# A change to a kernel

A Trainium2 kernel in raw Bass for eight cores. Each change is traced through the code before it is run; then its result is given, and at the end why.

## The inputs

From the reference program:

~~~python
kernel_name = 'mk_decoder_postln_d2_seqx_r8_21abf2'
~~~

The reference program's inputs, by name, type and shape, before any split over the cores:

~~~text
x: float32 [2, 512, 128]
ctx_768: float32 [2, 77, 96]
mask_1x1xSxS2_bk0: bool [1, 1, 512, 77]
L0_attn_ln_g: float32 [128]
L0_attn_ln_b: float32 [128]
L0_attn_Wq: float32 [128, 128]
L0_attn_bq: float32 [128]
L0_attn_Wk: float32 [128, 128]
L0_attn_bk: float32 [128]
L0_attn_Wv: float32 [128, 128]
L0_attn_bv: float32 [128]
L0_attn_Wo: float32 [128, 128]
L0_attn_bo: float32 [128]
L0_xattn_ln_gamma: float32 [128]
L0_xattn_ln_beta: float32 [128]
L0_xattn_Wq: float32 [128, 1024]
L0_xattn_Wkv: float32 [96, 2048]
L0_xattn_Wo: float32 [1024, 128]
L0_xattn_bo: float32 [128]
L0_ffn_shared_w1: float32 [512, 128]
L0_ffn_shared_b1: float32 [512]
L0_ffn_shared_w2: float32 [128, 512]
L0_ffn_shared_b2: float32 [128]
L0_ffn_router_w: float32 [8, 128]
L0_ffn_router_b: float32 [8]
L0_ffn_spec_w1: float32 [8, 512, 128]
L0_ffn_spec_b1: float32 [8, 512]
L0_ffn_spec_w2: float32 [8, 128, 512]
L0_ffn_spec_b2: float32 [8, 128]
L1_attn_ln_w: float32 [128]
L1_attn_ln_b: float32 [128]
L1_attn_Wq: float32 [128, 128]
L1_attn_Wk: float32 [128, 128]
L1_attn_Wv: float32 [128, 256]
L1_attn_Wb: float32 [128, 4]
L1_attn_o_norm_w: float32 [64]
L1_attn_Wo: float32 [256, 128]
L1_xattn_Wq: float32 [128, 128]
L1_xattn_bq: float32 [128]
L1_xattn_Wk: float32 [96, 128]
L1_xattn_bk: float32 [128]
L1_xattn_Wv: float32 [96, 128]
L1_xattn_bv: float32 [128]
L1_xattn_Wo: float32 [128, 128]
L1_xattn_bo: float32 [128]
L1_xattn_ln_gamma: float32 [128]
L1_xattn_ln_beta: float32 [128]
L1_ffn_gate_w: float32 [8, 128]
L1_ffn_expert_gate: float32 [8, 352, 128]
L1_ffn_expert_up: float32 [8, 352, 128]
L1_ffn_expert_down: float32 [8, 128, 352]
L1_ffn_shared_gate: float32 [352, 128]
L1_ffn_shared_up: float32 [352, 128]
L1_ffn_shared_down: float32 [128, 352]
~~~

## The kernel

This version passes the check below. Parts that the changes do not touch are left out, as marked.

~~~python
import numpy as np
import concourse.bass as bass
from concourse import mybir
from contextlib import ExitStack
FP = mybir.dt.float32
U32 = mybir.dt.uint32
I32 = mybir.dt.int32
U8 = mybir.dt.uint8
F16 = mybir.dt.float16
BF16 = mybir.dt.bfloat16
ALU = mybir.AluOpType
ACT = mybir.ActivationFunctionType
AX = mybir.AxisListType
CORES = 8
P = 128
B, S, D = 2, 512, 128
HT = S // P
OT = HT - 1
# ... lines 19 to 25 left out
E = 8
# ... lines 27 to 32 left out
GH, GK, GV = 4, 32, 64
CH = 32
HB = CH // 2
CT = P // CH
NC = S // CH
NM = HT * GH
# ... lines 39 to 48 left out
W = (28, 2, 4, 14, 8, 22, 4, 1, 18, 3, 3, 20, 12, 3, 26, 3, 0, 8, 12, 0, 3, 2, 4, 4, 3)
XS, WS, HS = 2.0 ** 10, 2.0 ** 6, 2.0 ** 4
# ... lines 51 to 71 left out
def program(nc, a):
    ctx = ExitStack()
    with ctx:
        def sb(name, shape, dt=FP):
            return ctx.enter_context(nc.sbuf_tensor(name, shape, dt))
        def sem(name):
            return ctx.enter_context(nc.semaphore(name))
        ps = ctx.enter_context(nc.psum_tensor("ps", [P, 8, 512], FP))
        ident = sb("ident", [P, P])
        tabs = sb("tabs", [P, TTOT])
        cols = sb("cols", [P, len(COLS)])
        valid = sb("valid", [P, HT])
        rows = sb("rows", [P, RTOT])
        spread = sb("spread", [CTX, EK * P])
        ctxT = sb("ctxT", [CD, CTX])
# ... lines 87 to 92 stand in the diff
        wxo = wx[:, 3 * XI:4 * XI].rearrange("p (c d) -> p c d", c=8)
        cwf = sb("cwf", [P, NE * 2 * F0])
        cw = cwf[:, :].bitcast(F16).rearrange("p (s e f) -> p s e f", s=2, e=NE)
        fb1 = sb("fb1", [P, NE, C0])
# ... lines 97 to 106 left out
        def col(n):
            return cols[:, COLS.index(n):COLS.index(n) + 1]
# ... lines 109 to 116 left out
        sm = sb("sm", [P, 512])
# ... lines 118 to 137 left out
        FROOM = NE * FW
        FSLOTS = 5
        ARENA = FROOM + 8064 + FSLOTS * FW
        arena = sb("arena", [P, ARENA])
        cut = Carve(arena, 0, ARENA)
        a_oth, a_zo, a_xdT = cut(HT, D), cut(HT, D), cut(S)
        a_q, a_prod, a_th, a_o = cut(S), cut(S), cut(S), cut(S)
        a_v = a_prod
        a_end = cut.at
        cut = Carve(arena, 0, ARENA)
# ... lines 148 to 157 left out
        cut = Carve(arena, FROOM, ARENA)
        hp = cut(2 * 2 * C0 * 512 // 2).bitcast(F16).rearrange("p (a s c n) -> p a s c n", a=2, s=2, n=512)
        cut = Carve(arena, FROOM, ARENA)
        d_raw = cut(KQ, GH * GK)
        d_kq = d_raw.rearrange("p t (h k) -> p t h k", h=GH)
        d_vb = arena[:, cut.at:cut.at + HT * GH * 96].rearrange("p (t n) -> p t n", t=HT)
        d_v = cut(HT, GH, GV)
        cut(HT * GH * (96 - GV))
        d_r = cut(HT, GH, GV + GK)
        d_u = cut(HT, GH, GV)
        d_sq = d_u.rearrange("p t h w -> p (t h w)")[:, 0:KQ * GH * GK].rearrange("p (t n) -> p t n", t=KQ)
        d_w = cut(HT, GH * GK)
        d_S = cut(NC, GV)
        d_P = cut(GH, CH)
        d_o = d_r.rearrange("p t h w -> p (t h w)")[:, 0:GH * GV]
        d_osq = d_r.rearrange("p t h w -> p (t h w)")[:, GH * GV:2 * GH * GV]
        d_end = cut.at
        assert max(b_end, d_end) <= ARENA - FSLOTS * FW
        f_stage = Carve(arena, ARENA - FSLOTS * FW, ARENA)(FSLOTS, FW)
# ... lines 177 to 186 stand in the diff
        inv_back = inv_a.rearrange("p (j a m) -> p a m j", a=2, m=NM)
        d_T = wx[:, 0:3 * S].rearrange("p (w n) -> p w n", w=3)
        d_wT = wx[:, 3 * S:3 * S + P]
        d_g = flat[:, 0:HT * GH * 96].rearrange("p (t n) -> p t n", t=HT)
        d_L = flat[:, 2048:2048 + NM * CH].rearrange("p (m j) -> p m j", j=CH)
        d_oT = wx[:, 3 * S + P:3 * S + 3 * P].rearrange("p (w n) -> p w n", w=2)
# ... lines 193 to 202 left out
        def s(name):
            if name not in sems:
                sems[name] = sem(name)
            return sems[name]
# ... lines 207 to 242 left out
        A, AD, X, F, G, EX, H = range(7)
# ... lines 244 to 259 left out
        def c_high_done(eng, e):
            eng.wait_ge(s("c_whigh"), HIGH_ORDER.index(e) + 1)
# ... lines 262 to 276 left out
        B_MAX, B_SUM, B_RS = 0, 208, 448
        RTILES = (HT, 1)
        def r_l(which):
            return sm[:, 64:64 + RTILES[which] * E].rearrange("p (t e) -> p t e", e=E)
        def r_e(which):
            return sm[:, 160:160 + RTILES[which] * E].rearrange("p (t e) -> p t e", e=E)
        beta = sm[:, 128:128 + NM]
        half_of = sm[:, 480:482]
        d_pair = sm[:, 192:224].rearrange("p (a h t) -> p a h t", a=2, h=GH)
        d_row = sm[:, 224:256]
        d_gate, d_gate_v = sm[:, 256:256 + NM], sm[:, 272:272 + NM]
        k_sq, k_inv, k_root = (rt[:, k, 0:NM] for k in range(3))
# ... lines 289 to 295 stand in the diff
        @block.sync
        def _(sp):
            for name, dst, src in LOADS:
                sp.dma_start(dst, src).then_inc(s("in_" + name), 16)
# ... lines 300 to 314 left out
            sp.dma_start(a["out"], res[:, OT, :]).then_inc(s("stored"), 16)
            sp.wait_ge(s("stored"), 16)
        @block.gpsimd
        def _(pool):
# ... lines 319 to 324 left out
            def root(n, v, y, rows=P):
                pool.wait_ge(s("v_ready"), roots[0] + 1)
                roots[0] += 1
                nc.gpsimd.tensor_tensor(y, v, minus_half[0:rows, 0:1].to_broadcast([rows, n]), ALU.pow).then_inc(
# ... lines 329 to 333 left out
            def c_scale(e):
                c_high_done(pool, e)
                stage = c_stage[e]
                nc.gpsimd.tensor_tensor(stage, stage, wscale[:, 0:1].to_broadcast([P, 2 * F0]), ALU.mult).then_inc(
                    s("c_scaled"), 1)
            def c_low_part(e):
                pool.wait_ge(s("c_scaled"), e - BY_DVE + 1)
                nc.gpsimd.tensor_tensor(cw[:, 1, e, :], c_stage[e], cw[:, 0, e, :],
                                        ALU.subtract).then_inc(s("c_split_pool"), 1)
# ... lines 343 to 355 left out
            nc.gpsimd.tensor_tensor(k_root, k_sq, minus_half[:, 0:1].to_broadcast([P, NM]), ALU.pow).then_inc(
# ... lines 357 to 364 left out
            nc.gpsimd.tensor_tensor(d_r[:, :, :, 0:GV], d_v, gates(d_gate_v, GV), ALU.mult).then_inc(s("d_r"), 1)
# ... lines 366 to 370 left out
            nc.gpsimd.tensor_tensor(wdo[:, :, :], wdo[:, :, :],
                                    col("d_on").unsqueeze(1).to_broadcast([P, 2, 128]), ALU.mult).then_inc(
# ... lines 373 to 383 left out
            for e in range(BY_DVE_F, NE):
                pool.wait_ge(s("f_scaled"), e - BY_DVE_F + 1)
                nc.gpsimd.tensor_tensor(fw[:, 1, e, :], f_stage[:, e % FSLOTS, :], fw[:, 0, e, :],
                                        ALU.subtract).then_inc(s("f_split_pool"), 1)
# ... lines 388 to 390 left out
            for g in range(NE - 1):
                pool.wait_ge(s("f_high"), g + 1)
                nc.gpsimd.tensor_tensor(f_hp[:, g % FS, 1], f_hid[:, g % FS], f_hp[:, g % FS, 0],
                                        ALU.subtract).then_inc(s("f_low"), 1)
            root(1, V_ONE, Y_ONE)
        @block.scalar
        def _(act):
# ... lines 398 to 406 left out
            def high_c(e):
                act.wait_ge(s("in_stage%d" % e), 16)
                nc.scalar.activation(cw[:, 0, e, :], c_stage[e], ACT.Copy, scale=WS).then_inc(
                    s("c_whigh"), 1)
            def high_f(e):
                act.wait_ge(s("in_stage%d" % (len(c_stage) - FSLOTS + e % FSLOTS)), 16 * (e // FSLOTS + 2))
                nc.scalar.activation(fw[:, 0, e, :], f_stage[:, e % FSLOTS, :], ACT.Copy, scale=WS).then_inc(
                    s("f_whigh"), 1)
            def scale_f(e):
                act.wait_ge(s("f_whigh"), e + 1)
                stage = f_stage[:, e % FSLOTS, :]
                nc.scalar.activation(stage, stage, ACT.Copy, scale=WS).then_inc(s("f_scaled"), 1)
# ... lines 419 to 424 left out
            turn(AD, "a_g", None, a_xdT)
            act.wait_ge(s("a_q_ps"), 1)
            nc.scalar.activation(a_q, ps[:, 0, :], ACT.Identity, bias=col("a_bq")).then_inc(s("a_q"), 1)
# ... lines 428 to 434 stand in the diff
                for k in range(2):
                    q = slice(XD * k, XD * k + XD)
                    ins = nc.scalar.activation(
                        b_kT[q, 4 * g:4 * g + 4, k, :],
                        ps[q, 6 + g, 0:4 * CTX].rearrange("p (c n) -> p c n", c=4), ACT.Copy)
                ins.then_inc(s("b_fold"), 1)
            for g in range(2):
                act.wait_ge(s("b_fold_ps"), B_FOLD["qT"] + g + 1)
                nc.scalar.activation(b_qT[:, 4 * g:4 * g + 4, :], ps[:, g, :].rearrange("p (c n) -> p c n", c=4),
                                     ACT.Copy).then_inc(s("b_fold"), 1)
            high_c(0)
            for g in range(2):
                act.wait_ge(s("b_fold_ps"), B_FOLD["vT"] + g + 1)
                for k in range(2):
                    q = slice(XD * k, XD * k + XD)
# ... lines 450 to 453 left out
            def b_keys(g):
# ... lines 455 to 457 left out
                nc.scalar.activation(b_z[:, o:o + n], ps[:, g, 0:n], ACT.Copy, scale=XD ** -0.5).then_inc(s("b_fold"), 1)
            def b_out_values(g):
                n = min(4, XK - 4 * g)
                act.wait_ge(s("b_fold_ps"), B_FOLD["vo"] + g + 1)
                nc.scalar.activation(b_vo[:, 4 * g:4 * g + n, :],
                                     ps[:, (3, 5, 4)[g], 0:P * n].rearrange("p (c n) -> p c n", c=n),
                                     ACT.Copy).then_inc(s("b_fold"), 1)
# ... lines 465 to 467 left out
            def b_exp(u):
                act.wait_ge(s("b_max"), u + 1)
                for j in range(UH):
                    ins = nc.scalar.activation(unit(u)[:, j, :], score_ps(u)[:, j // UC, j % UC, :], ACT.Exp,
                                               bias=per_head(u, B_MAX)[:, j:j + 1])
# ... lines 473 to 476 left out
            for i in range(NI):
                u = i - LAG
                t = u // 2
                if 0 <= u < UNITS:
                    for k0, k1 in ([(0, 4)] if u % 2 == 0 else [(8, XK)]):
                        act.wait_ge(s("b_turn_ps"), 3 * t + (1 if k0 == 0 else 3))
                        nc.scalar.activation(b_pT[:, k0:k1, :],
                                             ps[:, 4, 0:P * (k1 - k0)].rearrange("p (c n) -> p c n", n=P),
                                             ACT.Copy).then_inc(s("b_pT_act"), 1)
# ... lines 486 to 492 left out
            def split_x(which, w, dst):
                use = (F, H)[which]
                act.wait_ge(s("turned"), use + 1)
                nc.scalar.activation(dst[:, 0, :], ps[:, TURN_BANK[use], 0:w], ACT.Copy, scale=XS).then_inc(
# ... lines 497 to 503 left out
            for g in range(NE):
                if g >= 2:
                    act.wait_ge(s("c_y"), g - 1)
                for c in range(C0 + 1):
                    if c < C0:
# ... lines 509 to 511 left out
                        nc.scalar.activation(hid[:, g % 2, c, :], ps[:, c, :], ACT.Gelu_apprx_tanh,
                                             bias=fb1[:, g, c:c + 1], scale=1.0 / (XS * WS)).then_inc(s("c_h"), 1)
                    if c >= 1:
                        act.wait_ge(s("c_h"), C0 * g + c)
                        nc.scalar.activation(hp[:, g % 2, 0, c - 1, :], hid[:, g % 2, c - 1, :], ACT.Copy,
                                             scale=HS).then_inc(s("c_high"), 1)
                if g == 0:
                    act.wait_ge(s("r_gap"), 1)
                    r_gap = sm[:, 300:300 + HT]
                    nc.scalar.activation(r_gap, r_gap, ACT.Tanh, scale=0.5).then_inc(s("r_tanh"), 1)
                if g == 1:
                    act.wait_ge(s("c_combT_ps"), 1)
                    nc.scalar.activation(combT[:, :], ps[0:E, 6, :], ACT.Copy, scale=WS * HS).then_inc(
# ... lines 525 to 532 left out
            for b in range(2):
                act.wait_ge(s("d_k_ps"), b + 1)
                nc.scalar.activation(d_raw[:, 2 * b:2 * b + 2, :], keys[:, b, :, 0:GH * GK], ACT.Silu).then_inc(
                    s("d_silu"), 1)
            nc.scalar.activation(beta.rearrange("p (b t h) -> p b t h", b=2, t=2), keys[:, :, :, GH * GK:KB], ACT.Tanh,
                                 scale=0.5).then_inc(s("d_tanh"), 1)
            act.wait_ge(s("d_turn_ps"), 2)
            nc.scalar.activation(d_T[:, 0, 2 * P:S], ps[:, 6, 0:2 * P], ACT.Copy).then_inc(s("d_turn"), 1)
# ... lines 541 to 543 left out
            nc.scalar.activation(d_sq[:, HT, :], d_raw[:, HT, :], ACT.Square).then_inc(s("d_qsq"), 1)
            act.wait_ge(s("d_turn_ps"), 3)
            nc.scalar.activation(d_T[:, 2, P * OT:S], ps[:, 7, 3 * P:S], ACT.Copy).then_inc(s("d_turn"), 1)
            act.wait_ge(s("d_ab"), 1)
            need(act, "tabs")
            nc.scalar.activation(d_L.rearrange("p (h t) i -> p h t i", h=GH)[:, :, :, HB:CH],
                                 ps[:, 0:GH, :].rearrange("p h (t j) -> p h t j", t=HT)[:, :, :, HB:CH],
                                 ACT.Copy, scale=tab("low16")[:, CH - 1:CH]).then_inc(s("d_lower"), 1)
# ... lines 552 to 555 left out
            nc.scalar.activation(d_P, ps[:, 0:GH, P * OT + 2 * CH:P * OT + 3 * CH], ACT.Copy).then_inc(s("d_pt"), 1)
            act.wait_ge(s("e_side_ps"), 1)
            nc.scalar.activation(e_k1[:, :], ps[:, 7, 256:256 + CTX], ACT.Copy).then_inc(s("e_side"), 1)
            for n, (k0, k1) in enumerate(VG):
                act.wait_ge(s("e_side_ps"), n + 2)
                nc.scalar.activation(e_vb[:, k0:k1, :],
                                     ps[:, 4 + n % 2, 0:144 * (k1 - k0)].rearrange("p (k n) -> p k n", n=144),
                                     ACT.Copy).then_inc(s("e_side"), 1)
            for e in (4, 5, 6):
                high_f(e)
                scale_f(e)
            act.wait_ge(s("d_inv"), 1)
            nc.scalar.activation(d_X[:, :, HB:CH], inv_back[:, 1], ACT.Copy, scale=half_of[:, 1:2]).then_inc(
# ... lines 569 to 598 stand in the diff
            nc.scalar.activation(z[:, 0, :], ps[:, 1, 0:P], ACT.Square, accum_out=rt[:, 0, 48:49]).then_inc(s("e_qsq"), 1)
            act.wait_ge(s("e_q_ps"), 1)
            nc.scalar.activation(e_q, ps[:, 2, 0:P], ACT.Copy).then_inc(s("e_q"), 1)
            for k in range(0, EK, 4):
# ... lines 603 to 608 left out
            nc.scalar.activation(e_oT, ps[:, 7, 0:P], ACT.Copy).then_inc(s("e_oT"), 1)
            split_x(1, P, f_xs)
            def f_high(g):
# ... lines 612 to 614 left out
                nc.scalar.activation(f_hp[:, g % FS, 0], f_hid[:, g % FS], ACT.Copy).then_inc(s("f_high"), 1)
            for g in range(NE):
                if g >= FS:
                    act.wait_ge(s("f_low"), g - FS + 1)
                act.wait_ge(s("f_gate_ps"), g + 1)
# ... lines 620 to 626 stand in the diff
            f_high(NE - 1)
        @block.vector
        def _(dve):
            done = [0]
            def link(ins, between=None):
                done[0] += 1
                ins.then_inc(s("dve_chain"), 1)
                at = done[0]
                if between:
                    between()
                dve.wait_ge(s("dve_chain"), at)
# ... lines 638 to 691 left out
            def norm_own(tell=True):
# ... lines 693 to 695 left out
                return apply(pre, res, y, OT, HT, tell=tell)
# ... lines 697 to 705 left out
            def rowb(n, k):
                return row(n).unsqueeze(1).to_broadcast([P, k, ROFF[n][1]])
            def shift(bank):
                L, Ex, m = r_l(1), r_e(1), sm[:, 300:301]
                dve.wait_ge(s("r_logit"), 2)
# ... lines 711 to 717 stand in the diff
                top = r_top(n)
                for t in range(n):
                    ins = nc.vector.max(top[:, t, :], L[:, t, :])
                link(ins)
            def which_ones(n, L, between=None):
                top, at = r_top(n), sm[:, 352:352 + n * E].rearrange("p (t e) -> p t e", e=E)
# ... lines 724 to 726 left out
                link(nc.vector.tensor_copy(at, idx[:, 0:n, :]))
                return at
            def place(which, at):
                n = RTILES[which]
                top = r_top(n)
                iota = tab("iota").unsqueeze(1).to_broadcast([P, n, E])
# ... lines 733 to 741 left out
            r_gap = sm[:, 300:300 + HT]
            def gap(bank):
# ... lines 744 to 748 left out
                nc.vector.tensor_tensor(r_gap, top[:, :, 0], top[:, :, 1], ALU.subtract).then_inc(s("r_gap"), 1)
            def route_by_gap():
                at = which_ones(HT, r_l(0))
# ... lines 752 to 756 left out
            def route(eps, beside):
# ... lines 758 to 762 left out
                at = which_ones(1, L, beside[0])
# ... lines 764 to 788 left out
            link(apply(a_oth, a_zo, y[:, HT:2 * HT], at=HT))
            dve.wait_ge(s("z_ready"), HT)
            nc.vector.tensor_tensor(a_zo, z[:, :, :], a_zo, ALU.subtract).then_inc(s("z_ready"), HT)
            dve.wait_ge(s("a_q"), 1)
            dve.wait_ge(s("a_kd_ps"), 1)
            nc.vector.tensor_tensor(a_prod, a_q, ps[:, 1, :], ALU.mult).then_inc(s("a_prod"), 1)
            need(dve, "rows0")
            nc.vector.scalar_tensor_tensor(pre[:, :, :], res[:, :, :], 2.0, rowb("a_bo", HT), ALU.mult, ALU.add)
# ... lines 797 to 803 stand in the diff
            nc.vector.tensor_copy(ident_b[:, :], ident[:, :])
            nc.vector.tensor_scalar(mask_b[:, :, :], mask_b[:, :, :], 1.0, 1e30, ALU.subtract, ALU.mult).then_inc(
                s("b_mask"), 1)
            dve.wait_ge(s("a_y"), 1)
# ... lines 808 to 812 left out
            def split_c(e):
                c_high_done(dve, e)
                nc.vector.scalar_tensor_tensor(cw[:, 1, e, :], c_stage[e], WS, cw[:, 0, e, :], ALU.mult,
                                               ALU.subtract).then_inc(s("c_split"), 1)
# ... lines 817 to 850 left out
            def low_x(which, w, dst):
                dve.wait_ge(s("x_high"), which + 1)
                nc.vector.scalar_tensor_tensor(dst[:, 1, :], ps[:, TURN_BANK[(F, H)[which]], 0:w], XS, dst[:, 0, :],
                                               ALU.mult, ALU.subtract).then_inc(s("x_low"), 1)
# ... lines 855 to 863 left out
            def c_low(g):
                for c in range(C0):
                    dve.wait_ge(s("c_high"), C0 * g + c + 1)
                    nc.vector.scalar_tensor_tensor(hp[:, g % 2, 1, c, :], hid[:, g % 2, c, :], HS,
                                                   hp[:, g % 2, 0, c, :], ALU.mult,
                                                   ALU.subtract).then_inc(s("c_low"), 1)
            def split_f(e):
                dve.wait_ge(s("f_whigh"), e + 1)
                nc.vector.scalar_tensor_tensor(fw[:, 1, e, :], f_stage[:, e % FSLOTS, :], WS, fw[:, 0, e, :], ALU.mult,
                                               ALU.subtract).then_inc(s("f_split"), 1)
# ... lines 874 to 881 left out
                roots[0] += 1
            def e_keys_scaled():
                dve.wait_ge(s("v_root"), 1)
# ... lines 885 to 890 stand in the diff
                dve.wait_ge(s("c_y"), g + 1)
                gather(g, 4 + g % 2, range(HT), 1.0 / (WS * HS)).then_inc(s("c_acc"), 1)
                dve.wait_ge(s("c_acc"), g + 1)
# ... lines 894 to 897 left out
                if g in F_BESIDE_C:
                    split_f(F_BESIDE_C.index(g))
# ... lines 900 to 945 left out
            def at(room, off, *dims):
# ... lines 947 to 950 left out
            for sz in (2, 4, 8):
                g, step = HB // (2 * sz), 2 * sz * (CH + 1)
                parts = 2 if sz == 8 else 1
                w = sz // parts
                for second in range(2):
                    todo, off = [], 0
                    for p0 in range(0, sz, w):
                        if second:
                            ni, nk, nj = w, sz, p0 + w
                            left = "x", sz * (CH + 1) + CH * p0, CH, 0, 1, step
                            right = "t", 0, 0, 1, sz, sz * sz
                            out = at("x", sz * CH + CH * p0, (step, g), (CH, ni), (1, nk))
                        else:
                            ni, nk, nj = sz, w, sz - p0
                            left = "a", sz * CH + p0, CH, 0, 1, step
                            right = "x", (CH + 1) * p0, 0, 1, CH, step
# ... lines 967 to 979 left out
                    for out, prod in todo:
                        ins = nc.vector.tensor_reduce(out, prod, AX.X, ALU.add, negate=bool(second))
                    link(ins)
            nc.vector.transpose(inv_a, at("x", 0, (CH, HB), (0, 2), (1, HB))).then_inc(s("d_inv"), 1)
            dve.wait_ge(s("d_inv"), 1)
            nc.vector.tensor_scalar(d_X[:, :, 0:HB], inv_back[:, 0], half_of[:, 0:1], None, ALU.mult).then_inc(
# ... lines 986 to 988 left out
            nc.vector.tensor_tensor(d_Xb.rearrange("p (h t) i -> p h t i", h=GH),
                                    d_X.rearrange("p (h t) i -> p h t i", h=GH),
                                    d_gate.rearrange("p (t h) -> p h t", t=HT).unsqueeze(3).to_broadcast(
                                        [P, GH, HT, CH]), ALU.mult).then_inc(s("d_gated"), 1)
            dve.wait_ge(s("d_qsq"), 1)
            link(nc.vector.tensor_reduce(q_sq, d_sq[:, HT, :].rearrange("p (h k) -> p h k", k=GK), AX.X, ALU.add))
# ... lines 995 to 1028 stand in the diff
            dve.wait_ge(s("d_y"), 1)
            for h in range(GH):
                link(nc.vector.scalar_tensor_tensor(pre[:, OT, :], ps[:, Y_HEAD[h % 2], P * (h // 2):P * (h // 2) + P],
                                                    yy[:, h:h + 1], pre[:, OT, :], ALU.mult, ALU.add))
# ... lines 1033 to 1037 left out
            nc.vector.tensor_tensor(pre[:, OT, :], qp, row("e_bo"), ALU.add).then_inc(s("e_base"), 1)
            link(nc.vector.tensor_tensor(res[:, OT, :], res[:, OT, :], row("e_b"), ALU.add))
# ... lines 1040 to 1042 left out
            nc.vector.tensor_tensor(e_o.rearrange("p (h d) -> p h d", h=EH),
                                    ps[:, 6, 0:128].rearrange("p (h d) -> p h d", h=EH),
                                    den.unsqueeze(2).to_broadcast([P, EH, D // EH]), ALU.mult).then_inc(s("e_o"), 1)
# ... lines 1046 to 1057 left out
            def f_acc(g):
                dve.wait_ge(s("f_y"), g + 1)
                gather(g, 6 + g % 2, (OT,), 1.0 / (WS * HS)).then_inc(s("f_acc"), 1)
# ... lines 1061 to 1075 left out
            nc.vector.tensor_tensor(f_hp[:, last, 1], f_hid[:, last], f_hp[:, last, 0],
                                    ALU.subtract).then_inc(s("f_last"), 1)
# ... lines 1078 to 1081 left out
        def _(pe):
# ... lines 1083 to 1088 left out
            def keep_warm(n, bank, w=512, at=0, start=True):
                for _ in range(n):
                    mm(ps[:, bank, at:at + w], warm[:, 0:128], warm[:, 0:w], start=start, stop=True,
                       skip_group_check=not start)
# ... lines 1093 to 1121 left out
            pe.wait_ge(s("a_q"), 1)
# ... lines 1123 to 1158 left out
            pe.wait_ge(s("xT_ready"), X + 1)
            def b_scores(u):
# ... lines 1161 to 1168 left out
                for b in range(2):
                    bank = 2 * (u % 2) + b
                    o = UC * CTX * (2 * half + b)
                    mm(ps[:, bank, 0:UC * CTX], ident_b[:, :],
                       mask_b[:, t, :].unsqueeze(1).to_broadcast([P, UC, CTX]), start=True, stop=False,
                       skip_group_check=True)
# ... lines 1175 to 1251 left out
            def c_out(g):
                if g >= 2:
                    pe.wait_ge(s("c_acc"), g - 1)
                for c in range(C0):
                    pe.wait_ge(s("c_low"), C0 * g + c + 1)
                    for t in range(HT):
                        for i, (p, q) in enumerate(PASSES):
                            ins = mm(ps[:, 4 + g % 2, 128 * t:128 * t + 128],
# ... lines 1260 to 1262 left out
                                     skip_group_check=True)
# ... lines 1264 to 1293 left out
            mm(ps[:, 6, 3 * P:S], xT[:, P * OT:S], wd[:, KB:KB + P], start=True, stop=True).then_inc(s("d_q_ps"), 1)
# ... lines 1295 to 1311 left out
            nc.tensor.transpose(ps[:, 7, 3 * P:S], d_raw[:, HT, :], ident[:, :]).then_inc(s("d_turn_ps"), 1)
# ... lines 1313 to 1327 left out
            nc.tensor.transpose(ps[:, 7, 256:256 + CTX], e_kv[:, 0:128], ident[0:CTX, 0:CTX]).then_inc(
# ... lines 1329 to 1341 left out
            def in_chunks(out, left, right, start, stop):
                for h in range(GH):
                    for c in range(CT):
                        q = slice(CH * c, CH * c + CH)
                        ins = mm(out[q, 96 * h:96 * h + 96], left(h)[q, :], right[q, 96 * h:96 * h + 96],
                                 start=start(h), stop=stop, tile_position=(CH * c, CH * c), skip_group_check=True)
                return ins
            for t in range(HT):
                in_chunks(ps[:, t, :], lambda h: d_X[:, HT * h + t, :], d_r[:, t].rearrange("p h w -> p (h w)"),
                          lambda h: h == 0, False).then_inc(s("d_first_ps"), 1)
            pe.wait_ge(s("d_lower"), 1)
# ... lines 1353 to 1431 stand in the diff
                q, w = slice(GV * (h % 2), GV * (h % 2) + GV), h // 2
                ins = mm(ps[:, Y_HEAD[h % 2], P * w:P * w + P], d_oT[q, w, :], wdo[q, w, :],
                         start=True, stop=True, tile_position=(GV * (h % 2), 0))
# ... lines 1435 to 1437 left out
            mm(ps[:, 1, 0:P], ident[:, :], row("e_bq"), start=True, stop=False)
            keep_warm(W[11], 6)
            turn(EX, res, (OT,))
            pe.wait_ge(s("xT_ready"), EX + 1)
            mm(ps[:, 1, 0:P], xT[:, 0:P], we[:, 0, :], start=False, stop=True).then_inc(s("e_qt_ps"), 1)
            keep_warm(W[12], 6)
            pe.wait_ge(s("e_qs"), 1)
            nc.tensor.transpose(ps[:, 2, 0:P], e_qs, ident[:, :]).then_inc(s("e_q_ps"), 1)
# ... lines 1446 to 1462 left out
            nc.tensor.transpose(ps[:, 7, 0:P], e_o, ident[:, :]).then_inc(s("e_oT_ps"), 1)
# ... lines 1464 to 1532 left out
    same = {
        "ident": np.eye(P, dtype=np.float32), "tabs": tabs, "spread": spread,
        "cols": np.stack([i[n] for n in ("L0_attn_ln_g", "L0_attn_ln_b", "L0_attn_bq", "L0_attn_bv",
                                         "L0_xattn_ln_gamma", "L0_xattn_ln_beta", "L1_attn_ln_w", "L1_attn_ln_b")]
                         + [cat([i["L1_attn_o_norm_w"]] * (P // GV))], 1),
        "rows": cat([i["L0_attn_bo"], i["L0_xattn_bo"], i["L0_ffn_shared_b2"], i["L1_xattn_bq"],
# ... lines 1539 to 1559 left out
    for core in range(CORES):
        b, own = divmod(core, HT)
        after = P * (own + 1)
# ... lines 1563 to 1567 left out
    same = {k: np.ascontiguousarray(v) for k, v in same.items()}
# ... lines 1569 to 1576 left out
~~~

## The check

Each version is built for the chip and then run in the instruction-level simulator with its race detector on. The run must end, and the outputs must be finite and agree with the reference within bounds. A version can fail by a data race, a semaphore race, a deadlock, NaN or inf, wrong values, a read of memory that it has not written, or a refusal by the build. The simulator fills memory that was never written with NaN and refuses most reads of bytes that still belong to an earlier tile. The race detector takes semaphore waits and drains, with what follows from them, as order. Queue order serves between TensorE's matmuls and transposes, except in the row-tile case below; on another engine it does not order a compute instruction's write after an earlier compute instruction's read, whatever the distance. It also counts as data races, when nothing orders them, two engines on one PSUM bank and 32-partition quadrant, reads included; two matmuls from different row tiles of one tiling mode into one bank and quadrant; and two Pool instructions in which different Q7 cores both read or both write the same 16 partitions, the cores being counted from each operand's start partition. A wait on an engine's compute instruction covers its earlier compute instructions. Most reads of SBUF or PSUM bytes last written under another tensor's name are refused, padding included.

## Change 1, to the kernel above

~~~diff
--- before.py
+++ after.py
@@ -87,6 +87,7 @@
         mask_u8 = sb("mask_u8", [P, HT, CTX], U8)
         mask_b = sb("mask_b", [P, HT, CTX], BF16)
         ident_b = sb("ident_b", [P, P], BF16)
+        eye_b = sb("eye_b", [P, CH], BF16)
         wa = sb("wa", [P, 4, 128])
         wx = sb("wx", [P, 4 * XI])
         wxq, wxkv = wx[:, 0:XI], wx[0:CD, XI:3 * XI]
@@ -177,10 +178,13 @@
         cut = Carve(arena, max(b_end, FROOM + 4096), ARENA - FSLOTS * FW)
         xs = cut(S).bitcast(F16).rearrange("p (s n) -> p s n", s=2)
         flat = hid[:, :, :, :].rearrange("p a c n -> p (a c n)")
+        FIRST, LAST = CT * OT // 2, CT * OT
+        FOLDED = range(FIRST, LAST - 1)
         cut = Carve(cwf, 0, NE * 2 * F0)
-        d_m, d_X, d_Xb = cut(CT, HT * GK), cut(NM, CH), cut(NM, CH)
+        d_m, d_X, d_Xb = cut(CT, (HT + 2) * GK), cut(NM, CH), cut(NM, CH)
         e_kT, e_vb, e_pT = cut(EK * P), cut(EK, 144), cut(EK, P)
         e_qs, e_q, e_o, e_oT = cut(D), cut(P), cut(D), cut(P)
+        d_Q = cut(LAST - 1 - FIRST, GK)
         INV_A, INV_X, INV_T = (wx, 2048), (wx, 3072), (cwf, NE * 2 * F0 - 256)
         assert cut.at <= INV_T[1]
         inv_a, inv_x = wx[:, 2048:2048 + HB * CH], wx[:, 3072:3072 + HB * CH]
@@ -289,7 +293,22 @@
         q_sq = rt[:, 1, 48:48 + GH]
         K_SQ, K_ROOT = rt[0:CTX, 1, 32:33], rt[0:CTX, 1, 36:37]
         V_ONE, Y_ONE = rt[:, 0, 32:33], rt[:, 0, 36:37]
-        SB = (4, 5, 6, 7)
+        STEPS = (*range(FIRST), LAST - 1, *range(LAST, NC - 1))
+        M_BANK, JOI3, FOLD_BANKS = 4, 7, (5, 6)
+        def step_ps(n):
+            if n == LAST - 1:
+                return ps[:, JOI3, 0:GV]
+            o = GV * (0 if n < CT else 3 if n < FIRST else 4)
+            return ps[:, n % CT, o:o + GV]
+        def new_ps(n):
+            o = GV * (1 if n < LAST - 2 else 2)
+            return ps[:, n % CT, o:o + GV]
+        def to_next(k, n):
+            t, c = divmod(n, CT)
+            return d_m[k, c, GK * t:GK * t + GK]
+        def to_last(k, n):
+            t, c = divmod(n, CT)
+            return d_m[k, c, HT * GK + GK * (t - 1):HT * GK + GK * t]
         AHEAD = 4
         EARLY = 6
         block = ctx.enter_context(nc.Block())
@@ -428,7 +447,7 @@
             act.wait_ge(s("a_gap"), 1)
             nc.scalar.activation(a_th, ps[:, 4, :], ACT.Tanh, scale=0.5 * 8.0 ** -0.5).then_inc(s("a_th"), 1)
             act.wait_ge(s("a_v_ps"), 1)
-            nc.scalar.activation(a_v, ps[:, 3, :], ACT.Identity, bias=col("a_bv")).then_inc(s("a_v"), 1)
+            nc.scalar.activation(a_v, ps[:, 3, :], ACT.Identity, bias=col("a_bv")).then_inc(s("a_q"), 1)
             act.wait_ge(s("b_zero"), 2)
             for g in range(2):
                 act.wait_ge(s("b_fold_ps"), B_FOLD["k"] + g + 1)
@@ -569,30 +588,40 @@
                 s("d_half"), 1)
             for t in range(2):
                 act.wait_ge(s("d_first_ps"), t + 1)
-                nc.scalar.activation(d_vb[:, t, :], ps[:, t, 0:GH * 96], ACT.Copy).then_inc(s("d_first_act"), 1)
+                nc.scalar.activation(d_vb[:, t, :], ps[:, t, 0:GH * 96], ACT.Copy).then_inc(s("d_pass_act"), 1)
             for t in range(2):
                 act.wait_ge(s("d_taken_ps"), t + 1)
-                nc.scalar.activation(d_g[:, t, :], ps[:, 4 + t, 0:GH * 96], ACT.Copy).then_inc(s("d_taken_act"), 1)
+                nc.scalar.activation(d_g[:, t, :], ps[:, 4 + t, 0:GH * 96], ACT.Copy).then_inc(s("d_pass_act"), 1)
             act.wait_ge(s("d_uw_ps"), 2)
             uw = ps[:, 0:2, 0:GH * 96].rearrange("p t (h w) -> p t h w", h=GH)
-            nc.scalar.activation(d_w[:, 0:2, :].rearrange("p t (h k) -> p t h k", h=GH), uw[:, :, :, GV:96], ACT.Copy)
+            nc.scalar.activation(d_w[:, 0:2, :].rearrange("p t (h k) -> p t h k", h=GH), uw[:, :, :, GV:96], ACT.Copy,
+                                 scale=-1.0)
             nc.scalar.activation(d_u[:, 0:2], uw[:, :, :, 0:GV], ACT.Copy).then_inc(s("d_uw"), 1)
             act.wait_ge(s("d_wT_ps"), 1)
-            nc.scalar.activation(d_wT, ps[:, 4, 0:P], ACT.Copy).then_inc(s("d_wT"), 1)
+            nc.scalar.activation(d_wT, ps[:, 0, 0:P], ACT.Copy).then_inc(s("d_wT"), 1)
             act.wait_ge(s("d_mt"), 1)
-            nc.scalar.activation(d_m[:, 0:2, :], ps[:, 0:2, 0:HT * GK], ACT.Copy, scale=-1.0).then_inc(s("d_m"), 1)
+            nc.scalar.activation(d_m[:, 0:2, :], ps[:, M_BANK:M_BANK + 2, 0:(HT + 2) * GK], ACT.Copy).then_inc(s("d_m"), 1)
+            act.wait_ge(s("d_fold_ps"), 1)
+            nc.scalar.activation(d_S[:, FIRST + 1:FIRST + 3, :], ps[:, 2:4, GV:2 * GV], ACT.Copy)
+            nc.scalar.activation(d_S[:, LAST - 2:LAST, :],
+                                 bass.AP(tensor=ps[:, :, :].tensor, offset=512 + GV,
+                                         ap=[[8 * 512, P], [512 + GV, 2], [1, GV]]), ACT.Copy).then_inc(s("d_fold"), 1)
+            for j in range(len(FOLDED)):
+                act.wait_ge(s("d_fold_ps"), j + 2)
+                nc.scalar.activation(d_Q[:, j, :], ps[:, FOLD_BANKS[j % 2], 0:GK], ACT.Copy).then_inc(s("d_fold"), 1)
             for e in (7, 8):
                 high_f(e)
-                scale_f(e)
+            scale_f(7)
             act.wait_ge(s("d_o_ps"), 1)
             for w in range(2):
                 if w == 1:
                     act.wait_ge(s("d_on"), 1)
                 nc.scalar.activation(d_osq.rearrange("p (h w) -> p h w", h=GH)[:, 2 * w:2 * w + 2],
-                                     ps[:, 2 * w:2 * w + 2, GV:2 * GV], ACT.Square).then_inc(s("d_osq"), 1)
+                                     ps[:, 4 + 2 * w:4 + 2 * w + 2, GV:2 * GV], ACT.Square).then_inc(s("d_osq"), 1)
             act.wait_ge(s("d_oT_ps"), 1)
-            nc.scalar.activation(d_oT, ps[:, 5, 0:2 * P].rearrange("p (w n) -> p w n", w=2), ACT.Copy).then_inc(
+            nc.scalar.activation(d_oT, ps[:, 1, 0:2 * P].rearrange("p (w n) -> p w n", w=2), ACT.Copy).then_inc(
                 s("d_oT"), 1)
+            scale_f(8)
             table(ACT.Exp)
             turn(EX, w=P)
             act.wait_ge(s("e_qt_ps"), 1)
@@ -620,7 +649,7 @@
                 nc.scalar.activation(f_hid[:, g % FS].rearrange("p c n -> p (c n)"), ps[:, 2 + 2 * (g % 2), 0:C1 * P],
                                      ACT.Silu, scale=1.0 / (XS * WS)).then_inc(s("f_silu"), 1)
                 if g == 0:
-                    act.wait_ge(s("r_shift"), 1)
+                    act.wait_ge(s("r_gap"), 2)
                     nc.scalar.activation(r_e(1), r_e(1), ACT.Tanh, scale=0.5).then_inc(s("r_tanh"), 1)
                 if g >= 1:
                     f_high(g - 1)
@@ -711,7 +740,7 @@
                 link(nc.vector.tensor_copy(L, ps[:, bank, 0:E].rearrange("p (t e) -> p t e", e=E)))
                 link(nc.vector.tensor_reduce(m, L, AX.X, ALU.max))
                 nc.vector.tensor_tensor(Ex, L, m.unsqueeze(2).to_broadcast([P, 1, E]),
-                                        ALU.subtract).then_inc(s("r_shift"), 1)
+                                        ALU.subtract).then_inc(s("r_gap"), 1)
             def r_top(n):
                 return sm[:, 320:320 + n * E].rearrange("p (t e) -> p t e", e=E)
             def likeliest(n, L):
@@ -797,7 +826,7 @@
             dve.wait_ge(s("a_th"), 1)
             dve.wait_ge(s("a_vd_ps"), 1)
             link(nc.vector.scalar_tensor_tensor(a_th, a_th, -1.0, ps[:, 2, :], ALU.add, ALU.mult))
-            dve.wait_ge(s("a_v"), 1)
+            dve.wait_ge(s("a_q"), 2)
             nc.vector.scalar_tensor_tensor(a_o, a_th, 0.5, a_v, ALU.mult, ALU.add).then_inc(s("a_o"), 1)
             need(dve, "mask")
             link(nc.vector.tensor_copy(mask_b[:, :, :], mask_u8[:, :, :]))
@@ -885,6 +914,8 @@
                 nc.vector.tensor_scalar(e_kv[:, 0:128], e_kv[:, 0:128], K_ROOT, None, ALU.mult).then_inc(s("e_kn"), 1)
             c_low(0)
             route_by_gap()
+            link(nc.vector.tensor_reduce(sm[:, 192:224], ident[:, :].rearrange("p (g j) -> p j g", j=CH), AX.X, ALU.add))
+            nc.vector.tensor_copy(eye_b[:, :], sm[:, 192:224])
             for g in range(NE):
                 if g + 1 < NE:
                     c_low(g + 1)
@@ -995,34 +1026,33 @@
             link(nc.vector.tensor_scalar(q_sq, q_sq, 1e-6, 1e-5 * GK, ALU.add, ALU.mult))
             for t in range(2, HT):
                 dve.wait_ge(s("d_first_ps"), t + 1)
-                nc.vector.tensor_copy(d_vb[:, t, :], ps[:, t, 0:GH * 96]).then_inc(s("d_first_dve"), 1)
+                nc.vector.tensor_copy(d_vb[:, t, :], ps[:, t, 0:GH * 96]).then_inc(s("d_pass_dve"), 1)
             for t in range(2, HT):
                 dve.wait_ge(s("d_taken_ps"), t + 1)
-                nc.vector.tensor_copy(d_g[:, t, :], ps[:, 4 + t, 0:GH * 96]).then_inc(s("d_taken_dve"), 1)
+                nc.vector.tensor_copy(d_g[:, t, :], ps[:, 4 + t, 0:GH * 96]).then_inc(s("d_pass_dve"), 1)
             dve.wait_ge(s("d_uw_ps"), HT)
             uw = ps[:, 2:HT, 0:GH * 96].rearrange("p t (h w) -> p t h w", h=GH)
-            nc.vector.tensor_copy(d_w[:, 2:HT, :].rearrange("p t (h k) -> p t h k", h=GH), uw[:, :, :, GV:96])
+            nc.vector.tensor_scalar(d_w[:, 2:HT, :].rearrange("p t (h k) -> p t h k", h=GH), uw[:, :, :, GV:96], -1.0,
+                                    None, ALU.mult)
             nc.vector.tensor_copy(d_u[:, 2:HT], uw[:, :, :, 0:GV]).then_inc(s("d_uw"), 1)
             dve.wait_ge(s("d_mt"), 1)
-            nc.vector.tensor_scalar(d_m[:, 2:CT, :], ps[:, 2:CT, 0:HT * GK], -1.0, None, ALU.mult).then_inc(s("d_m"), 1)
-            for n in range(NC - 1):
-                step = ps[:, SB[n % len(SB)], GV * (n // len(SB)):GV * (n // len(SB)) + GV]
-                dve.wait_ge(s("d_step"), n + 1)
+            nc.vector.tensor_copy(d_m[:, 2:CT, :], ps[:, M_BANK + 2:M_BANK + CT, 0:(HT + 2) * GK]).then_inc(s("d_m"), 1)
+            for k, n in enumerate(STEPS):
+                dve.wait_ge(s("d_step"), k + 1)
                 if n == 0:
-                    ins = nc.vector.tensor_copy(d_S[:, 1, :], step)
-                else:
-                    ins = nc.vector.tensor_tensor(d_S[:, n + 1, :], step, d_S[:, n, :], ALU.add)
-                ins.then_inc(s("d_state"), 1)
-                dve.wait_ge(s("d_state"), n + 1)
+                    nc.vector.tensor_copy(d_S[:, 1:2 * CT + 2:2 * CT, :],
+                                          ps[:, 0, 0:2 * GV].rearrange("p (n v) -> p n v", v=GV)).then_inc(s("d_state"), 1)
+                    continue
+                nc.vector.tensor_copy(d_S[:, n + 1, :], step_ps(n)).then_inc(s("d_state"), 1)
             dve.wait_ge(s("d_ws"), 1)
-            nc.vector.tensor_tensor(d_u[:, OT], d_u[:, OT], ps[:, 0:GH, 0:GV], ALU.subtract).then_inc(s("d_u"), 1)
+            nc.vector.tensor_tensor(d_u[:, OT], d_u[:, OT], ps[:, 4:4 + GH, 0:GV], ALU.add).then_inc(s("d_u"), 1)
             vv, yy = rt[:, 0, 0:GH], rt[:, 2, 0:GH]
             dve.wait_ge(s("d_o_ps"), 1)
             for w in (1, 0):
                 if w == 0:
                     dve.wait_ge(s("d_osq"), 1)
                 nc.vector.tensor_copy(d_o.rearrange("p (h w) -> p h w", h=GH)[:, 2 * w:2 * w + 2],
-                                      ps[:, 2 * w:2 * w + 2, GV:2 * GV]).then_inc(s("d_on"), 1)
+                                      ps[:, 4 + 2 * w:4 + 2 * w + 2, GV:2 * GV]).then_inc(s("d_on"), 1)
             dve.wait_ge(s("d_osq"), 2)
             link(nc.vector.tensor_reduce(vv, d_osq.rearrange("p (h w) -> p h w", h=GH), AX.X, ALU.add))
             root(yy, nc.vector.scalar_tensor_tensor(vv, vv, 1.0 / GV, q_sq, ALU.mult, ALU.add))
@@ -1353,79 +1383,113 @@
             pe.wait_ge(s("d_zero"), 3)
             pe.wait_ge(s("e_side"), len(VG) + 1)
             for t in range(HT):
-                pe.wait_ge(s("d_first_act" if t < 2 else "d_first_dve"), t % 2 + 1)
+                pe.wait_ge(s("d_pass_act" if t < 2 else "d_pass_dve"), t % 2 + 1)
                 in_chunks(ps[:, 4 + t, :], lambda h: d_L[:, HT * h + t, :], d_vb[:, t, :],
                           lambda h: True, True).then_inc(s("d_taken_ps"), 1)
             pe.wait_ge(s("d_gated"), 1)
             for t in range(HT):
-                pe.wait_ge(s("d_taken_act" if t < 2 else "d_taken_dve"), t % 2 + 1)
+                pe.wait_ge(s("d_pass_act" if t < 2 else "d_pass_dve"), t % 2 + 3)
                 in_chunks(ps[:, t, :], lambda h: d_Xb[:, HT * h + t, :], d_g[:, t, :],
                           lambda h: False, True).then_inc(s("d_uw_ps"), 1)
             keep_warm(W[17], 7)
+            for c in range(CT):
+                mm(ps[:, M_BANK + c, 0:(HT + 2) * GK], ident_b[:, :], eye_b[:, :].unsqueeze(1).to_broadcast([P, HT + 2, GK]),
+                   start=True, stop=False, skip_group_check=True)
             pe.wait_ge(s("d_uw"), 2)
-            nc.tensor.transpose(ps[:, 4, 0:128], d_w[:, OT, :], ident[:, :]).then_inc(s("d_wT_ps"), 1)
+            nc.tensor.transpose(ps[:, 0, 0:128], d_w[:, OT, :], ident[:, :]).then_inc(s("d_wT_ps"), 1)
             for c in range(CT):
                 q = slice(CH * c, CH * c + CH)
                 for t in range(HT):
                     for h in range(GH):
-                        ins = mm(ps[GK * h:GK * h + GK, c, GK * t:GK * t + GK], d_w[q, t, GK * h:GK * h + GK],
-                                 d_kq[q, t, h, :], start=True, stop=True, tile_position=(CH * c, GK * h))
+                        k, wk = slice(GK * h, GK * h + GK), d_w[q, t, GK * h:GK * h + GK]
+                        ins = mm(ps[k, M_BANK + c, GK * t:GK * t + GK], wk, d_kq[q, t, h, :], start=False, stop=True,
+                                 tile_position=(CH * c, GK * h), skip_group_check=True)
+                        if CT * t + c in FOLDED:
+                            o = HT * GK + GK * (t - 1)
+                            ins = mm(ps[k, M_BANK + c, o:o + GK], d_kq[q, t, h, :], wk, start=False, stop=True,
+                                     tile_position=(CH * c, GK * h), skip_group_check=True)
             ins.then_inc(s("d_mt"), 1)
-            def d_new(n):
+            def d_new(n, out, start, stop):
                 t, c = divmod(n, CT)
-                q, o = slice(CH * c, CH * c + CH), GV * (n // len(SB))
+                q = slice(CH * c, CH * c + CH)
                 for h in range(GH):
-                    ins = mm(ps[GK * h:GK * h + GK, SB[n % len(SB)], o:o + GV], d_kq[q, t, h, :], d_u[q, t, h, :],
-                             start=(n < len(SB)), stop=(n == 0), tile_position=(CH * c, GK * h),
+                    k = slice(GK * h, GK * h + GK)
+                    ins = mm(out[k, :], d_kq[q, t, h, :], d_u[q, t, h, :], start=start, stop=stop,
+                             tile_position=(CH * c, GK * h), skip_group_check=True)
+                return ins
+            def in_heads(out, left, right, start, stop):
+                for h in range(GH):
+                    k = slice(GK * h, GK * h + GK)
+                    ins = mm(out[k, :], left(k), right(k), start=start, stop=stop, tile_position=(GK * h, GK * h),
                              skip_group_check=True)
                 return ins
+            def folded(k, n):
+                return to_next(k, LAST - 1) if n == LAST - 1 else d_Q[k, LAST - 2 - n, :]
             def d_against_state(n):
                 c = n - CT * OT
                 for w, side in enumerate((d_wT[:, CH * c:CH * c + CH], d_T[:, 2, CH * n:CH * n + CH])):
                     for h in range(GH):
                         k = slice(GK * h, GK * h + GK)
-                        ins = mm(ps[CH * c:CH * c + CH, h, GV * w:GV * w + GV], side[k, :], d_S[k, n, :],
+                        ins = mm(ps[CH * c:CH * c + CH, 4 + h, GV * w:GV * w + GV], side[k, :], d_S[k, n, :],
                                  start=(w == 0), stop=(w == 0), tile_position=(GK * h, CH * c),
                                  skip_group_check=True)
                 if c == CT - 1:
                     ins.then_inc(s("d_ws"), 1)
+            for n in FOLDED:
+                if n % CT:
+                    ins = d_new(n, new_ps(n), n < LAST - 2, True)
+            ins.then_inc(s("d_fold_ps"), 1)
             pe.wait_ge(s("d_wT"), 1)
-            for n in range(AHEAD):
-                ins = d_new(n)
-            ins.then_inc(s("d_step"), 1)
-            keep_warm(W[18], SB[2], 2 * P, 2 * P, False)
+            d_new(2 * CT, new_ps(2 * CT), True, True)
+            d_new(0, step_ps(0), False, True).then_inc(s("d_step"), 1)
+            pe.wait_ge(s("d_fold"), 1)
+            for n in range(1, AHEAD):
+                d_new(n, step_ps(n), False, False)
             pe.wait_ge(s("d_m"), 2)
-            for n in range(1, NC - 1):
-                t, c = divmod(n, CT)
-                o = GV * (n // len(SB))
+            d_new(LAST - 1, step_ps(LAST - 1), True, False)
+            for n in range(1, FIRST):
+                j = n - 1
+                m = LAST - 2 - j
                 pe.wait_ge(s("d_state"), n)
-                for h in range(GH):
-                    k = slice(GK * h, GK * h + GK)
-                    ins = mm(ps[k, SB[n % len(SB)], o:o + GV], d_m[k, c, GK * t:GK * t + GK], d_S[k, n, :],
-                             start=False, stop=True, tile_position=(GK * h, GK * h), skip_group_check=True)
-                ins.then_inc(s("d_step"), 1)
-                if n + AHEAD - 1 < NC - 1:
-                    d_new(n + AHEAD - 1)
-                if n >= CT * OT:
-                    d_against_state(n)
-                keep_warm(W[9] if n < CT * OT else W[21], SB[(n + 2) % len(SB)], 2 * P, 2 * P, False)
-            pe.wait_ge(s("d_state"), NC - 1)
-            d_against_state(NC - 1)
-            keep_warm(W[20], SB[1])
+                in_heads(step_ps(n), lambda k: to_next(k, n), lambda k: d_S[k, n, :], False, True).then_inc(s("d_step"), 1)
+                pe.wait_ge(s("d_fold"), j + 1)
+                in_heads(ps[:, FOLD_BANKS[j % 2], 0:GK], lambda k: to_last(k, m), lambda k: folded(k, m + 1), True,
+                         True).then_inc(s("d_fold_ps"), 1)
+                in_heads(step_ps(LAST - 1), lambda k: folded(k, m + 1), lambda k: d_S[k, m + 1, :], False, False)
+                if n + AHEAD - 1 < FIRST:
+                    d_new(n + AHEAD - 1, step_ps(n + AHEAD - 1), False, False)
+                keep_warm(W[9], M_BANK, 2 * P)
+            for n in range(LAST, LAST + AHEAD):
+                d_new(n, step_ps(n), False, False)
+            pe.wait_ge(s("d_fold"), len(FOLDED) + 1)
+            pe.wait_ge(s("d_state"), FIRST)
+            in_heads(step_ps(LAST - 1), lambda k: folded(k, FIRST), lambda k: d_S[k, FIRST, :], False, True).then_inc(
+                s("d_step"), 1)
+            keep_warm(W[21], 3, 2 * P)
+            for n in range(LAST, NC):
+                at = STEPS.index(n - 1) + 1
+                pe.wait_ge(s("d_state"), at)
+                if n < NC - 1:
+                    in_heads(step_ps(n), lambda k: to_next(k, n), lambda k: d_S[k, n, :], False, True).then_inc(
+                        s("d_step"), 1)
+                d_against_state(n)
+                if n < NC - 1:
+                    keep_warm(W[21], 3, 2 * P)
+            keep_warm(W[20], 3)
             pe.wait_ge(s("d_causal"), 1)
             pe.wait_ge(s("d_u"), 1)
             for h in range(GH):
                 for c in range(CT):
                     q = slice(CH * c, CH * c + CH)
-                    ins = mm(ps[q, h, GV:2 * GV], d_P[q, h, :], d_u[q, OT, h, :], start=False, stop=True,
+                    ins = mm(ps[q, 4 + h, GV:2 * GV], d_P[q, h, :], d_u[q, OT, h, :], start=False, stop=True,
                              tile_position=(CH * c, CH * c), skip_group_check=True)
             ins.then_inc(s("d_o_ps"), 1)
-            keep_warm(W[13], 6)
+            keep_warm(W[13], 3)
             pe.wait_ge(s("d_on"), 2)
             for w in range(2):
-                ins = nc.tensor.transpose(ps[:, 5, 128 * w:128 * w + 128], d_o[:, 128 * w:128 * w + 128], ident[:, :])
+                ins = nc.tensor.transpose(ps[:, 1, 128 * w:128 * w + 128], d_o[:, 128 * w:128 * w + 128], ident[:, :])
             ins.then_inc(s("d_oT_ps"), 1)
-            keep_warm(W[10], 6)
+            keep_warm(W[10], 3)
             pe.wait_ge(s("d_wdo"), 1)
             pe.wait_ge(s("d_oT"), 1)
             for h in range(GH):
~~~

### Trace

1. Hunks, in order.
- `eye_b` [128, 32] BF16 is added.
- `FIRST`=6, `LAST`=12, `FOLDED`=6..10. `d_m` widens from 128 to 192 columns per c, and `d_Q` [5, 32] is added in `cwf`.
- `STEPS`=(0..5, 11, 12, 13, 14), with `step_ps`, `new_ps`, `to_next` and `to_last`.
- ACT: the `a_v` semaphore is folded into `a_q`. `d_first_*` and `d_taken_*` become `d_pass_*`. `d_w` is negated, `d_wT` comes from bank 0 and `d_m` from banks 4-7. Copies to `d_S` and `d_Q` appear under `d_fold`. `scale_f(8)` moves later and o moves to banks 4-7.
- `r_shift` is folded into `r_gap`.
- DVE: `eye_b` is built through sm[192:224], and the state loop becomes plain copies.
- PE: identity seeding of banks 4-7, folded products, reordered `d_new` calls, and new banks throughout.

2. Merged semaphores. ACT increments `a_q` after q and again after v; the waits are 1, 1 and 2. `r_gap` reaches 1 in `gap` and 2 in `shift`, and ACT waits for 1, then 2. `d_pass_act` counts 1,2 for the first pass and 3,4 for the second, and PE waits `t % 2 + 1`, then `t % 2 + 3`. Each semaphore has one incrementing engine, so the values stay unambiguous.

3. `eye_b`. Does the copy read a finished reduce? `link(...)` waits on `dve_chain`. The reduce sums ident[p, 32g+j] over g, giving 1 where p%32 = j, in fp32. PE reads `eye_b` after its `d_pass_dve` waits, which cover earlier DVE instructions. A later overwrite of sm[192:224] as `d_pair` sits behind DVE's own `c_acc` wait. Closed.

4. Space in `cwf`. `d_m` grows by 256 floats and `d_Q` adds 160, 1664 bytes in all. NE, F0 and EK stand in omitted lines, so the sum against `assert cut.at <= INV_T[1]` cannot be formed.

5. Seeding. Before the four identity matmuls PE has waited for `d_pass_act` 4 and `d_pass_dve` 4, so readers of banks 4-7 are finished. Columns 0:192 are written and their bits set. The accumulations with `start=False` use column 32t, or 128+32(t-1) for chunks 6..10, at most 192. In bank 4+c every small matmul has row tile c. Both operands of the seed are bf16. The sign agrees: `d_w` is -w, `d_m` is I - wk, and `d_u` now adds.

6. New terms before the chain. n=6 goes to bank 2 cols 64:128 (start), n=7 to bank 3 (start), n=9 to bank 1 (start), and n=10 to bank 2 cols 128:192 without start; those bits were cleared by n=6, so it overwrites. ACT copies banks 2,3 to S[7],S[8]. The hand-built AP has offset 576 and step 576: bank 1 col 64, then bank 2 col 128, giving S[10],S[11]. Correct.

7. Bank 0. PE waits `d_wT`, then runs `d_new(8)` into 64:128 with start and `d_new(0)` into 0:64 onto cleared bits, incrementing `d_step` to 1. DVE copies both with slice 1:10:8, that is S[1] and S[9]. Correct; the row tile is 0 for both.

8. Now the first trip of the chain. PE's order is:
- `d_new(0, ...).then_inc(s("d_step"), 1)`
- `pe.wait_ge(s("d_fold"), 1)`
- `d_new(1..3)`, with no increment
- `pe.wait_ge(s("d_m"), 2)`
- `d_new(11, ps[:, 7, 0:64], True, False)`
- n=1: `pe.wait_ge(s("d_state"), 1)`, then `in_heads(step_ps(1), ...)`.

`d_new(1)` has c=1, so `tile_position=(32, 32h)` and output bank 1, quadrant h, cols 0:64. `in_heads` has `tile_position=(32h, 32h)` and the same bank, quadrant and columns. For h=0, 2 and 3 the row tiles differ: 1 against 0, 2 and 3, both in 32x32 mode. What orders them?

9. Test of each wait. `d_state` 1 comes from DVE after `d_step` 1, attached to `d_new(0)`, which precedes `d_new(1)`. `d_m` 2 depends on `d_mt`, earlier still. `d_fold` 1 is waited on before `d_new(1)` is issued. None depends on completion of `d_new(1)`. Nor does queue order help: the check excludes row tiles from it. The Trainium skill's PSUM page says different row tiles must not access one bank at the same time and that software must synchronise them, with an error or silently wrong sums otherwise. In the removed code the increment followed all of `range(AHEAD)`, so `d_state` 1 covered `d_new(1)`; that cover is gone. This is a race.

10. The same fault recurs in bank 7. `d_new(11)` uses row tile 3 (c=3) in quadrants 0..3. At n=1 `in_heads(step_ps(LAST - 1), ...)` writes those quadrants from row tile h. The intervening waits, `d_state` 1 and `d_fold` 1, are both satisfied by work that does not depend on `d_new(11)`. Quadrants 0, 1 and 2 are unordered.

11. Do n=2 and later suffer? At n=2 the wait `d_state` 2 follows `d_step` 2, attached to `in_heads(step_ps(1))` and issued after `d_new(2)` and `d_new(3)`. For n=4, `d_new(4)` is issued in trip 1; `d_state` 4 depends on `d_step` 4 from trip 3. For n=12, `d_state` 7 depends on `d_step` 7, attached after `d_new(12..15)`. These are covered, so the gap is at the first trip.

12. Folding. j=0: m=10, folded(11)=`to_next(11)`, output to bank 5 as Q[0]. j=2 reuses bank 5 after `d_fold` 3, when ACT has copied j=0 and j=1. Last, j=4: m=6 writes Q[4]; PE waits `d_fold` 6. The product M_m^T times the earlier folded matrix is the right lhsT, since `to_last` is the transpose of `to_next`. Q indices 0..4 fit.

13. Tail. `d_against_state` writes bank 4+h from row tile h, after `d_fold` 6 and `d_state` 7, so earlier matmuls and readers of banks 5, 6 and 7 are finished. The `d_P` matmuls use row tile c in those banks after `d_u`, which follows `d_ws`. The extra `d_new(15)` lands in unused bank 3 columns. No deadlock: every waited count is reached.

14. Weighing. Values, counts and operands hold up. The `cwf` assertion is the one item that could not be totalled. The fault met first is in bank 1: `d_new(1)` against `in_heads(step_ps(1))`, from different row tiles in one quadrant with no intervening covering wait, followed by the bank 7 pair. The missing order is structural and does not depend on timing. The forecast is a data race report.

Verdict before the run: it fails with a data race (chance of passing: 10 in 100).

### Result

The version failed with a data race.

~~~text
PsumBankConflict: PSUM bank conflict (core 0): PE WRITE(ps) and the earlier PE WRITE(ps) both use PSUM bank 1, partitions 0-31, and nothing orders them: the earlier instruction is PE instruction #1274 and engine PE is only synchronized with PE instructions through #1273. PSUM collision: two Tensor Engine matmuls from different row tiles (stationary operands at SBUF partitions 32 and 0, tiling mode 32x32) write the same PSUM bank quadrant (partitions 0-31 and 0-31) without ordering. The PE array runs different row tiles of one tiling mode concurrently; on trn2 this is NRT error 1004 (PSUM_COLLISION) at 4 or more fp32 columns per matmul and silently wrong sums at 1-2 columns.
Prior Instruction I-2930 :  PE Matmult wait:S[d_fold]>=1 out=[dt.float32@ps_set+512:[[4096, 32], [1, 64]]] in=[dt.float32@arena_set+788224:[[24192, 32], [1, 64]], dt.float32@arena_set+784512:[[24192, 32], [1, 32]]] start_tensor_calc=False stop_tensor_calc=False tile_size=(32, 32) tile_position=(32, 0) 
Current Instruction I-2948 :  PE Matmult wait:S[d_state]>=1 out=[dt.float32@ps_set+512:[[4096, 32], [1, 64]]] in=[dt.float32@arena_set+15680:[[24192, 32], [1, 64]], dt.float32@cwf_set+192:[[9216, 32], [1, 32]]] start_tensor_calc=False stop_tensor_calc=True tile_size=(32, 32) tile_position=(0, 0) 
~~~

## Trying a fix

Steps 8 to 10 found it: I-2930 (row tile 32) is `d_new(1)`, I-2948 (row tile 0) is trip 1's `in_heads`. Moving the `d_step` increment to `d_new(11)` covers banks 1 and 7. `d_new(13)` has the same slip against `in_heads(step_ps(5))`; `d_state` 6 must precede it.

~~~diff
--- before.py
+++ after.py
@@ -1442,10 +1442,10 @@
             pe.wait_ge(s("d_wT"), 1)
             d_new(2 * CT, new_ps(2 * CT), True, True)
-            d_new(0, step_ps(0), False, True).then_inc(s("d_step"), 1)
+            d_new(0, step_ps(0), False, True)
             pe.wait_ge(s("d_fold"), 1)
             for n in range(1, AHEAD):
                 d_new(n, step_ps(n), False, False)
             pe.wait_ge(s("d_m"), 2)
-            d_new(LAST - 1, step_ps(LAST - 1), True, False)
+            d_new(LAST - 1, step_ps(LAST - 1), True, False).then_inc(s("d_step"), 1)
             for n in range(1, FIRST):
                 j = n - 1
@@ -1460,8 +1460,8 @@
                     d_new(n + AHEAD - 1, step_ps(n + AHEAD - 1), False, False)
                 keep_warm(W[9], M_BANK, 2 * P)
+            pe.wait_ge(s("d_state"), FIRST)
             for n in range(LAST, LAST + AHEAD):
                 d_new(n, step_ps(n), False, False)
             pe.wait_ge(s("d_fold"), len(FOLDED) + 1)
-            pe.wait_ge(s("d_state"), FIRST)
             in_heads(step_ps(LAST - 1), lambda k: folded(k, FIRST), lambda k: d_S[k, FIRST, :], False, True).then_inc(
                 s("d_step"), 1)
~~~

`d_state` 1 now follows `d_new(1..3)` and `d_new(11)`. `d_state` 6 follows `in_heads(step_ps(5))` and the Vector read of bank 1, so `d_new(13)` is ordered after both. Counts stay ten; `d_fold` 1 and `d_m` 2 need no `d_step`, so no cycle arises. `d_step` 7 still follows `d_new(12..15)`. The remaining risk is a fault in omitted lines, such as the banks in `Y_HEAD`, or wrong values. Chance of passing: 85 in 100.

The patched version passed the check.

The pass confirms that the reported pair is ordered. The patched version was not run on a chip. The patch cures by ordering, with matmuls and operands kept. It gives up the Vector copy of step 0 starting before `d_new` 1 to 3 and 11 are issued. `d_new` 12, 14 and 15 wait for `d_state` 6 too, which only 13 needed. The bank 7 and `d_new(13)` repairs were not tested alone.

## Why change 1 failed

The rule comes from the check's text and the Trainium skill's PSUM page: matmuls from different row tiles of one mode need explicit order on a bank and quadrant, and queue order does not serve. Before the change, the first `d_step` increment followed all of `range(AHEAD)`, so `d_state` 1 covered `d_new(1)`.

On a chip the overlap is forbidden, and at 64 columns the message gives error 1004. Yet twelve matmuls of `d_new(2)`, `d_new(3)` and `d_new(11)` and a `d_state` wait lie between the two, so whether they would overlap in time is unclear and not run.

The trace in hindsight. The forecast was right; steps 8 and 9 decided it and name the reported pair.

Step 11 is false in "These are covered, so the gap is at the first trip." `d_new(13)` ran after the loop in bank 1, row tile 1. Trip 5's `in_heads(step_ps(5), ...)` wrote that bank from row tiles 0 to 3. Its `d_step` 6 was awaited only later, by `d_state` 6, and `d_fold` 5 comes from trip 4. The vector engine's copy of `step_ps(5)` also reads bank 1, and it too was awaited only by that `d_state` 6. The patched version takes that wait ahead of `d_new(12..15)`.

Step 10's bank 7 pair is unordered by the printed waits, though no run reported it; the patched version orders it by attaching `d_step` 1 to `d_new(11)`. Step 4 rested on left-out sizes; the build reached simulation, so the assertion held.

To carry over. When an increment moves to an earlier matmul in a reordered TensorE chain, list each later matmul it no longer covers, and check it both ways against other row tiles in the same bank and quadrant. When a matmul is issued ahead of a wait that used to precede it, as `d_new(13)` was, check it against the earlier matmuls from other row tiles and the other engines' accesses in its bank and quadrant, after the loop too.
